# A change to a kernel

A Trainium2 kernel in raw Bass. Each change is traced through the code before it is run; then its result is given, and at the end why.

## The inputs

From the reference program:

~~~python
kernel_name = 'mk_flamingo_gated_d2_seqx_r8_786ae6'
~~~

The reference program's inputs, by name, type and shape:

~~~text
x: float32 [16, 56, 128]
ctx_1024: float32 [16, 1500, 128]
mask_BxS2_ff1: float32 [16, 1500]
mask_BxS2_if1: int32 [16, 1500]
g_xattn: float32 [2]
g_ffn: float32 [2]
L0_xattn_wq: float32 [128, 128]
L0_xattn_wk: float32 [128, 128]
L0_xattn_wv: float32 [128, 128]
L0_xattn_ln_gamma: float32 [128]
L0_xattn_ln_beta: float32 [128]
L0_xattn_dense_w: float32 [128, 128]
L0_xattn_dense_b: float32 [128]
L0_ffn_w_gate: float32 [512, 128]
L0_ffn_w_up: float32 [512, 128]
L0_ffn_w_down: float32 [128, 512]
L1_xattn_W_q: float32 [128, 128]
L1_xattn_b_q: float32 [128]
L1_xattn_W_k: float32 [128, 128]
L1_xattn_b_k: float32 [128]
L1_xattn_W_v: float32 [128, 128]
L1_xattn_b_v: float32 [128]
L1_xattn_W_o: float32 [128, 128]
L1_xattn_b_o: float32 [128]
L1_ffn_gate_w: float32 [8, 128]
L1_ffn_w1: float32 [512, 8, 128]
L1_ffn_b1: float32 [8, 512]
L1_ffn_w2: float32 [128, 8, 512]
L1_ffn_b2: float32 [8, 128]
~~~

## The kernel

This version passes the check below. Parts that the changes do not touch are left out, as marked.

~~~python
from contextlib import ExitStack
import concourse.bass as bass
from concourse import mybir
ALU = mybir.AluOpType
ACT = mybir.ActivationFunctionType
AX = mybir.AxisListType
F32 = mybir.dt.float32
BF16 = mybir.dt.bfloat16
I32 = mybir.dt.int32
B, S, D = 16, 56, 128
S2 = 1500
H, DK = 16, 8
T, TK = 12, 125
GT, NG = 4, 3
NT = B // 2
HALF = 64
ND = B * S // 128
COLS = NT * 128
INNER = 512
FC = INNER // 128
E = 8
HQ = H * S
HQ2 = HQ // 2
CH = HQ // 128
KC = 3
KCW = S2 // KC
PAIRW = 2 * S
PW = 32
NPAIR = H // 2
SLOTS = 2 * NG
KVW = D + H
EPS_LN, EPS_IN = 1e-5, 1e-6
ROUND = 12582912.0
SCALE = 1.0 / float(DK) ** 0.5
KEY_PART = (0, 0, 0, 1, 1, 2)
QUERY_PART = (0, 1, 2, 0, 1, 0)
STACK = len(KEY_PART)
ROWS = 2 * DK
ONES = STACK * ROWS
KSW = NPAIR * S2 + 128 - TK
MXS = [f"MX{n}" for n in range(CH * KC)]
PLACES = [["MX0", "MX1", "V0"], ["MX2", "MX3", "MX4"], ["DEN", None, "V1"], ["MX5", "MX6", "V2"],
          ["MX7", "WO", "K0"], ["MX8", "MX9", "MX10"], ["MX11", "MX12", "K1"], ["MX13", "MX14", "MX15"],
          ["MX16", "MX17", "K2"], ["MX18", "MX19", "MX20"], [None, None, None], ["SH", None, None]]
ALL = [u for places in PLACES for u in places if u]
ENDS = ["DEN", "WO"]
EARLY = ["K0", "K1", "K2", "V0", "V1", "V2", "K0'", "K1'", "K2'"]
REST_LATER = 3
def kind(unit):
    return "side" if unit[0] in "KV" else "aux"
def units(w, of=None):
    if not isinstance(w, int):
        now = ALL
    elif w < 0:
        now = EARLY + MXS + ["SH"]
    elif w >= B - 1:
        now = ENDS
    else:
        now = [u for u in ALL if not (w == 0 and u in ENDS) and not (w == B - 2 and u[0] == "K")]
    return [u for u in now if of is None or kind(u) == of]
def count_at(w, unit):
    k = kind(unit)
    n = units(w, k).index(unit)
    if isinstance(w, int):
        return 0, n + sum(len(units(j, k)) for j in range(-1, w))
    each = len(units(w, k))
    return each, n + len(units(-1, k)) + len(units(0, k)) - each
def filled(w, unit):
    m, c = count_at(w, unit)
    return c + 1 if m == 0 else w * m + (c + 1)
def bank_of(w, unit):
    return 6 if kind(unit) == "side" else 4 + count_at(w, unit)[1] % 2
def free_of(w, unit):
    return "side_free" if kind(unit) == "side" else f"aux_free{bank_of(w, unit)}"
def emptied(w, unit):
    m, c = count_at(w, unit)
    if kind(unit) == "aux":
        m, c = m // 2, c // 2
    return c + 1 if m == 0 else w * m + (c + 1)
def loads(b, par, n=1):
    return 8 * n * b + (16 - 8 * par) * n
def in_pairs(eng, body, pairs):
    body(0)
    with eng.Fori(1, pairs - 1) as i:
        body(i)
    body(pairs - 1)
def build(nc, xh, ctxT, m0, m1, gates, rows, bq, bk, wkv0, wq0, dense0, wg0, wu0, wd0, wq1, wk1, wv1, wo1,
          gatew, w1, b1, w2, b2, bv, ident_in, hmask_in, hmask1_in, pmask_in,
          den_sel_in, rank_in, out):
    with ExitStack() as ctx:
        def sb(name, shape, dt=F32):
            return ctx.enter_context(nc.sbuf_tensor(name, shape, dt))
        sems = {}
        def sem(name):
            if name not in sems:
                sems[name] = ctx.enter_context(nc.semaphore(name))
            return sems[name]
# ... lines 98 to 110 left out
        hmask = sb("hmask", [128, H])
# ... lines 112 to 120 left out
        row = sb("row", [128, 4, D])
        GAMMA, BETA, DENSE_B, B_O = range(4)
# ... lines 123 to 135 left out
        em2 = sb("em2", [128, B * T])
# ... lines 137 to 144 left out
        kvall = sb("kvall", [128, B, KVW])
# ... lines 146 to 148 left out
        rk = sb("rk", [128, 2, GT, 2])
        wv = sb("wv", [128, 2, GT])
        arena = sb("arena", [128, 8240])
        KN = arena[:, 0:3072].rearrange("p (s t d) -> p s t d", s=6, t=GT)
        VN = arena[:, 3072:6192].rearrange("p (s t d) -> p s t d", s=6, t=GT)
        SQ = arena[:, 6192:8240].rearrange("p (s n) -> p s n", s=2)
# ... lines 155 to 173 left out
        KP = [[sb(f"KP{n}_{k}", [128, S2], BF16) for k in range(3)] for n in range(2)]
        krest = kvall[:, :, :].rearrange("p b n -> p (b n)")[:, 0:S2]
        QP = [wgub[:].rearrange("p k n -> p (k n)"), xqb[:].rearrange("p t d -> p (t d)"), xqT[:]]
        QD = [[sb(f"QD{n}_{k}", [128, 2, S], BF16) for k in range(3)] for n in range(2)]
        KS = [sb("KS0", [128, KSW], BF16)[:], arena[:, 0:KSW // 2 + 1].bitcast(BF16)[:, 0:KSW]]
        QS = [sb(f"QS{n}", [128, HQ], BF16) for n in range(2)]
        Qb = [sb(f"Qb{n}", [128, H, S], BF16) for n in range(2)]
        Vp = [sb(f"Vp{n}", [128, T, NPAIR, PW]) for n in range(2)]
        P = [sb(f"P{n}", [128, HQ]) for n in range(2)]
        mx = sb("mx", [128, CH, KC])
        mneg = sb("mneg", [128, CH], BF16)
        O = sb("O", [128, 2 * PAIRW])
# ... lines 186 to 201 left out
        ps = ctx.enter_context(nc.psum_tensor("ps", [128, 8, 512], F32))
        ps2 = ps[:, :, :].rearrange("p b n -> p (b n)")
        def bank4(k):
            return ps2[:, 512 * k:512 * k + 1024].rearrange("p (t d) -> p t d", t=NT)
        mixed = nc.dram_tensor("mixed", (B, H * S, DK), F32, kind="Internal").ap()
        x_flat = nc.dram_tensor("x_flat", (B * S, D), F32, kind="Internal").ap()
        pg_flat = nc.dram_tensor("pg_flat", (B * S, E), F32, kind="Internal").ap()
        block = ctx.enter_context(nc.Block())
        def bc(ap, n, shape):
            return ap.unsqueeze(n).broadcast_to(shape)
        @block.sync
        def _(sp):
            sp.dma_start(x[:], xh).then_inc(sem("x_in"), 16)
            sp.dma_start(ident[:], ident_in).then_inc(sem("x_in"), 16)
            sp.dma_start(wkv[:], wkv0).then_inc(sem("wkv_in"), 16)
            sp.dma_start(row[:], rows).then_inc(sem("setup_in"), 16)
            sp.dma_start(wq0_sb[:], wq0).then_inc(sem("setup_in"), 16)
            sp.dma_start(em[0:TK, :], m0).then_inc(sem("setup_in"), 16)
            sp.dma_start(hmask[:], hmask_in).then_inc(sem("setup_in"), 16)
            sp.dma_start(gate_sb[:], gates).then_inc(sem("setup_in"), 16)
            def load_ctx0(b, par, wait):
                if wait:
                    sp.wait_ge(sem("y_ready"), NG * (b - 1))
                sp.dma_start(cT[par][:], ctxT[:, bass.ds(b * S2, S2)]).then_inc(sem(f"ctx0_in{par}"), 16)
            def pair0(i):
                for par in range(2):
                    load_ctx0(2 * i + par, par, not (isinstance(i, int) and i == 0))
# ... lines 229 to 237 left out
            for par in range(2):
                sp.wait_ge(sem("y_ready"), NG * (B - 1 + par))
                sp.dma_start(cT[par][:], ctxT[:, S2 * par:S2 * par + S2]).then_inc(sem(f"ctx1_in{par}"), 16)
            sp.wait_ge(sem("att0_ready"), 1)
# ... lines 242 to 251 left out
            def load_ctx1(w, par):
                sp.wait_ge(sem("side_ready"), filled(w - 1, "V2"))
                sp.dma_start(cT[par][:], ctxT[:, bass.ds((w + 2) * S2, S2)]).then_inc(sem(f"ctx1_in{par}"), 16)
            def stack(b, par, first_pair):
                if not first_pair:
                    sp.wait_ge(sem("sc_ready"), T * (b - 1))
                sp.wait_ge(sem("kp3_ready"), b + 1)
                for j, part in enumerate(KEY_PART):
                    sp.dma_start(KS[par][ROWS * j:ROWS * j + ROWS, 0:NPAIR * S2].rearrange("r (p n) -> r p n", p=NPAIR),
                                 KP[par][part][:]).then_inc(sem(f"stacked{par}"), 16)
                sp.wait_ge(sem("q_ready"), b + 1)
                for j, part in enumerate(QUERY_PART):
                    sp.dma_start(QS[par][ROWS * j:ROWS * j + ROWS, :].rearrange("r (p n) -> r p n", p=NPAIR),
                                 QD[par][part][:].rearrange("p k s -> p (k s)")).then_inc(sem(f"stacked{par}"), 16)
            def pair1(i):
                fixed = isinstance(i, int)
                for par in range(2):
                    w = 2 * i + par
                    if not (fixed and w + 2 >= B):
                        load_ctx1(w, par)
                    if not (fixed and w == B - 1):
                        if fixed and w == 0:
                            sp.wait_ge(sem("ks1_ready"), 1)
                        stack(w + 1, 1 - par, fixed and w == 0)
            stack(0, 0, True)
            in_pairs(sp, pair1, B // 2)
            def experts(i):
                for par in range(2):
                    e = 2 * i + par
                    first = isinstance(i, int) and i == 0
                    if not first:
                        sp.wait_ge(sem("h_ready"), 8 * (e - 1))
                    sp.dma_start(w1_sb[par], w1[:, bass.ds(e * INNER, INNER)]).then_inc(sem(f"w1_in{par}"), 16)
                    sp.dma_start(b1_sb[par][:], b1[:, bass.ds(e * FC, FC)]).then_inc(sem(f"b1_in{par}"), 16)
                    if not first:
                        sp.wait_ge(sem("down_ready"), 2 * (e - 1))
                    sp.dma_start(w2_sb[par], w2[:, bass.ds(e * INNER, INNER)]).then_inc(sem(f"w2_in{par}"), 16)
            experts(0)
            for ready, count, src, flat, dst, name in (("ln_done", 3, x, x_flat, xd, "xd"),
# ... lines 291 to 303 left out
        LATE = 18 * 16
        @block.tensor
        def _(pe):
            def transpose_tiles(src, bank, done):
                for t in range(NT):
                    ins = nc.tensor.transpose(bank4(bank)[:, t, :], src[:, t, :], ident[:])
                    if t % 4 == 3:
                        ins.then_inc(sem(done), 1)
            def project_tiles(lhs, ready, w, bank, done):
                for t in range(NT):
                    if t % 4 == 0:
                        pe.wait_ge(sem(ready), t // 4 + 1)
                    ins = nc.tensor.matmul(bank4(bank)[:, t, :], lhs[:, 128 * t:128 * t + 128], w,
                                           start=True, stop=True)
                ins.then_inc(sem(done), 1)
# ... lines 319 to 323 left out
            def y_group(b, par, g, first):
# ... lines 325 to 332 left out
                else:
                    pe.wait_ge(sem("kn_ready"), n - 2)
                    pe.wait_ge(sem("vn_ready"), n - 2)
                for t in range(GT):
                    c0 = (GT * g + t) * TK
                    ins = nc.tensor.matmul(ps2[0:TK, 1024 * g + 256 * t:1024 * g + 256 * t + 256],
                                           cT[par][:, c0:c0 + TK], wkv[:].rearrange("p k d -> p (k d)"),
                                           start=True, stop=True)
                ins.then_inc(sem("y_ready"), 1)
            def kv_group(b, par, g, first):
                n = NG * b + g
                if g == 0 and not first:
                    pe.wait_ge(sem("kv_read"), b - 1)
                pe.wait_ge(sem("kp_ready"), n + 1)
                pe.wait_ge(sem("vn_ready"), n + 1)
                pe.wait_ge(sem("emc_ready"), n + 1)
                s6 = NG * par + g
                for t in range(GT):
                    ins = nc.tensor.matmul(ps[:, 6 + par, 0:D + 2], KN[0:TK, s6, t, :], VN[0:TK, s6, t, :],
                                           start=(g == 0 and t == 0), stop=(g == NG - 1 and t == GT - 1))
                ins.then_inc(sem("kv_done"), 1)
            pe.sem_inc(sem("kv_done"), SLOTS)
            y_group(0, 0, 0, True)
            pe.wait_ge(sem("q0_ready"), 1)
            transpose_tiles(t0, 4, "q0T_ps")
            for g in range(1, NG):
                y_group(0, 0, g, True)
            def pair(i):
                first = isinstance(i, int) and i == 0
                last = isinstance(i, int) and i == B // 2 - 1
                for g in range(NG):
                    y_group(2 * i + 1, 1, g, False)
                    kv_group(2 * i, 0, g, first)
                for g in range(NG):
                    if not last:
                        y_group(2 * i + 2, 0, g, False)
                    kv_group(2 * i + 1, 1, g, first)
            in_pairs(pe, pair, B // 2)
            def fill(w, unit, b, par):
# ... lines 372 to 383 left out
                elif unit[0] == "V":
                    g = int(unit[1])
                    for t in range(GT):
                        c0 = (GT * g + t) * TK
                        ins = nc.tensor.matmul(ps[0:TK, bank, 128 * t:128 * t + 128], cT[par][:, c0:c0 + TK],
                                               wv1_sb[:], start=True, stop=True)
                elif unit[:2] == "MX":
# ... lines 391 to 397 left out
                elif unit == "SH":
                    pe.wait_ge(sem("mneg_ready"), b + 1)
                    for c in range(CH):
                        for k in range(2):
                            lo, hi = max(128 * c, HQ2 * k), min(128 * c + 128, HQ2 * k + HQ2)
                            if lo < hi:
                                r = ONES - 32 * k
# ... lines 405 to 419 left out
            for b in range(B):
                t, r = b // 2, HALF * (b % 2)
                ins = nc.tensor.matmul(ps[r:r + HALF, t // 3, KVW * (t % 3):KVW * (t % 3) + KVW],
                                       qT[:, HALF * b:HALF * b + HALF], kvall[:, b, :], start=True, stop=True)
            ins.then_inc(sem("nd_ready"), 1)
            pe.wait_ge(sem("wabs_ready"), 1)
# ... lines 426 to 473 left out
            def scores(b, par, t, k, first):
# ... lines 475 to 480 left out
                for p in range(4 * k, 4 * k + 4):
                    c0 = S2 * p + TK * t
                    ins = nc.tensor.matmul(ps[:, 2 * (t % 2) + k, PAIRW * (p % 4):PAIRW * (p % 4) + PAIRW],
                                           KS[par][:, c0:c0 + 128], QS[par][:, PAIRW * p:PAIRW * p + PAIRW],
                                           start=True, stop=True)
                if k == 1:
                    ins.then_inc(sem("sc_ready"), 1)
            def weigh(b, par, t, first):
                n = b * T + t
                pe.wait_ge(sem("p_ready"), n + 1)
                if t == 0 and not (first and par == 0):
                    pe.wait_ge(sem("o_ready"), b)
                for p in range(NPAIR):
                    r, c = PW * (p % 4), PAIRW * (p // 4)
                    ins = nc.tensor.matmul(ps[r:r + PW, 7, c:c + PAIRW], Vp[par][0:TK, t, p, :],
                                           P[t % 2][0:TK, PAIRW * p:PAIRW * p + PAIRW],
                                           start=(t == 0 and p < 4), stop=(t == T - 1), skip_group_check=True)
                ins.then_inc(sem("pv_done"), 1)
            def window(w, par, first_pair):
                def unit_at(t, place):
                    unit = PLACES[t][place]
                    if unit in units(w):
                        b = w - 1 if unit in ENDS else w + 2 if unit[0] == "K" else w + 1
                        fill(w, unit, b, par if unit[0] == "K" else 1 - par)
                first = first_pair and par == 0
                for t in range(T):
                    scores(w, par, t, 0, first)
# ... lines 508 to 510 left out
                    if t > 0:
                        weigh(w, par, t - 1, first_pair)
                    elif not first:
                        weigh(w - 1, 1 - par, T - 1, first_pair)
                    unit_at(t, 2)
            pe.wait_ge(sem("filled"), 1)
            for unit in MXS + ["SH"]:
                fill(-1, unit, 0, 0)
            def pair1(i):
                fixed = isinstance(i, int)
                for par in range(2):
                    window(2 * i + par, par, fixed and i == 0)
# ... lines 523 to 534 left out
            def up(e, par, first):
                pe.wait_ge(sem(f"w1_in{par}"), loads(e, par))
                xv = xT[:].rearrange("p (b q) -> p b q", q=HALF)
                for c in range(FC):
                    for k in range(2):
                        u = 2 * c + k
                        if not (first and u < 4):
                            pe.wait_ge(sem("h_ready"), 8 * e + u - 3)
                        nc.tensor.matmul(ps[:, u % 4, 0:8 * S], w1_sb[par][:, 128 * c:128 * c + 128],
                                         xv[:, 8 * k:8 * k + 8, 0:S], start=True, stop=True).then_inc(sem("up_ps"), 1)
# ... lines 545 to 557 left out
            def second_biases():
                pe.wait_ge(sem("pgd_in"), 16)
                pe.wait_ge(sem("pg_ready"), 1)
                nc.tensor.transpose(ps[0:ND * E, 7, 0:128], pgd[:].rearrange("p t e -> p (t e)"),
                                    ident[:]).then_inc(sem("pgT_ps"), 1)
                pe.wait_ge(sem("pgT_ready"), 1)
                for k in range(2):
                    ins = nc.tensor.matmul(ps[:, 6 + k, 0:128 * min(4, ND - 4 * k)], pgT[:], b2_sb[:, 4 * k:min(ND, 4 * k + 4), :],
                                           start=True, stop=True)
                ins.then_inc(sem("b2_ps"), 1)
            up(0, 0, True)
            def pair2(i):
                fixed = isinstance(i, int)
                first, last = fixed and i == 0, fixed and i == E // 2 - 1
                up(2 * i + 1, 1, False)
                if first:
                    second_biases()
                down(2 * i, 0, first)
                if not last:
                    up(2 * i + 2, 0, False)
                if first:
                    pe.wait_ge(sem("b2_done"), 1)
                down(2 * i + 1, 1, first)
            in_pairs(pe, pair2, E // 2)
        @block.scalar
        def _(act):
            def ln_std(n, eps):
                act.wait_ge(sem("ln_var"), n)
                nc.scalar.activation(sd[:], mv[:, :, 1], ACT.Sqrt, bias=eps[:]).then_inc(sem("ln_std"), 1)
            def copy_halves(dst, bank, done, ready):
                for k in range(2):
                    act.wait_ge(sem(done), k + 1)
                    nc.scalar.copy(dst[:, 512 * k:512 * k + 512], ps[:, bank + k, :]).then_inc(sem(ready), 1)
            act.wait_ge(sem("setup_done"), 1)
            ln_std(1, eps_ln)
            copy_halves(xT, 0, "xT0_ps", "xT0_ready")
            ln_std(2, eps_in)
            copy_halves(qT, 4, "q0T_ps", "q0T_ready")
            def square(b, par, g, first_pair):
                n, k = NG * b + g, NG * par + g
                act.wait_ge(sem("y_ready"), n + 1)
                if not (first_pair and k < 2):
                    act.wait_ge(sem("ss_ready"), n - 1)
                nc.scalar.activation(SQ[0:TK, k % 2, :], ps2[0:TK, 1024 * g:1024 * g + 1024], ACT.Square,
                                     scale=float(D) ** -0.5).then_inc(sem("sq_ready"), 1)
            def deviation(n, k):
                act.wait_ge(sem("ss_ready"), n + 1)
                nc.scalar.activation(sdk[0:TK, k % 2, :], ss[0:TK, k % 2, :], ACT.Sqrt,
                                     bias=eps_in[0:TK, :]).then_inc(sem("sdk_ready"), 1)
            def values(n, k):
                act.wait_ge(sem("kn_ready"), n + 1)
                act.wait_ge(sem("kv_done"), n + 1)
                for t in range(GT):
                    c0 = 1024 * (k % NG) + 256 * t + D
                    ins = nc.scalar.activation(VN[0:TK, k, t, 0:D], ps2[0:TK, c0:c0 + D], ACT.Copy,
                                               scale=wv[0:TK, k % 2, t:t + 1])
                ins.then_inc(sem("vn_ready"), 1)
            def pair(i):
                first = isinstance(i, int) and i == 0
                for par in range(2):
                    for g in range(NG):
                        k = NG * par + g
                        n = NG * (2 * i + par) + g
                        square(2 * i + par, par, g, first)
                        if not (first and k < 1):
                            values(n - 1, (k - 1) % SLOTS)
                        deviation(n, k)
            in_pairs(act, pair, B // 2)
            values(NG * B - 1, SLOTS - 1)
            act.wait_ge(sem("setup_in"), 80)
            nc.scalar.activation(th[:], gate_sb[:], ACT.Tanh).then_inc(sem("th_ready"), 1)
            def values1(w, g, b, par):
                act.wait_ge(sem("side_ready"), filled(w, f"V{g}"))
                if g == 0 and not (isinstance(b, int) and b < 2):
                    act.wait_ge(sem("pv_done"), T * (b - 1))
                nc.scalar.copy(Vp[par][0:TK, GT * g:GT * g + GT, :, 1:1 + 2 * DK],
                               ps[0:TK, bank_of(w, f"V{g}"), :].rearrange("p (t j d) -> p t j d", t=GT, j=NPAIR)
                               ).then_inc(sem("side_free"), 1)
            def key_part1(w, unit, b, par):
                k = int(unit[1])
                act.wait_ge(sem("side_ready"), filled(w, unit))
                nc.scalar.activation(KP[par][0][:, KCW * k:KCW * k + KCW], ps[:, bank_of(w, unit), 0:KCW],
                                     ACT.Identity, bias=bk_sb[:]).then_inc(sem("kp1_ready"), 1)
            def key_part2(w, prime, b, par):
                act.wait_ge(sem("side_free"), emptied(w, "K2" + prime))
                nc.scalar.copy(KP[par][1][:], krest).then_inc(sem("kp2_ready"), 1)
            act.wait_ge(sem("filled"), 1)
            for unit in EARLY[0:3]:
                key_part1(-1, unit, 0, 0)
            key_part2(-1, "", 0, 0)
            copy_halves(xT, 4, "attT_ps", "attT_ready")
# ... lines 649 to 676 left out
            def exponentials(b, par, t, first):
                n = b * T + t
                act.wait_ge(sem("sc_ready"), n + 1)
                if not (first and t < 2):
                    act.wait_ge(sem("pv_done"), n - 1)
                act.wait_ge(sem("kb_ready"), 1)
                src = ps[0:TK, 2 * (t % 2):2 * (t % 2) + 2, 0:HQ2]
                nc.scalar.activation(P[t % 2][0:TK, :].rearrange("p (k n) -> p k n", k=2), src, ACT.Exp,
                                     scale=kscale[0:TK, bass.ds(n, 1)],
                                     bias=kbias[0:TK, bass.ds(n, 1)]).then_inc(sem("p_ready"), 1)
            def take_sums(b):
                act.wait_ge(sem("pv_done"), T * (b + 1))
                if not (isinstance(b, int) and b == 0):
                    act.wait_ge(sem("on_ready"), b)
                nc.scalar.copy(O[:], ps[:, 7, 0:2 * PAIRW]).then_inc(sem("o_ready"), 1)
# ... lines 692 to 707 left out
                        elif unit[0] == "K":
                            key_part1(w, unit, w + 2, par)
            in_pairs(act, pair1, B // 2)
            take_sums(B - 1)
            ln_std(6, eps_ln)
            copy_halves(xT, 0, "xT2_ps", "xT2_ready")
            act.wait_ge(sem("logit_ready"), 1)
            nc.scalar.activation(pr[:], pr[:], ACT.Exp).then_inc(sem("pexp_ready"), 1)
            def inner(e, par, first_pair):
                act.wait_ge(sem(f"b1_in{par}"), loads(e, par))
                for u in range(8):
                    c, k = divmod(u, 2)
                    act.wait_ge(sem("up_ps"), 8 * e + u + 1)
                    if u == 0 and not first_pair:
                        act.wait_ge(sem("down_ready"), 2 * (e - 1))
                    nc.scalar.activation(hT[:, par, c, 8 * S * k:8 * S * k + 8 * S], ps[:, u % 4, 0:8 * S],
                                         ACT.Gelu_apprx_tanh,
                                         bias=b1_sb[par][:, c:c + 1]).then_inc(sem("h_ready"), 1)
            def pair2(i):
                for par in range(2):
                    inner(2 * i + par, par, isinstance(i, int) and i == 0)
            in_pairs(act, pair2, E // 2)
        @block.gpsimd
        def _(pool):
            for n in range(2):
                nc.gpsimd.memset(Vp[n][:], 0.0)
            for n in range(2):
                nc.gpsimd.memset(QS[n][:], 0.0)
            nc.gpsimd.memset(KS[0], 1.0).then_inc(sem("zeroed"), 1)
            pool.wait_ge(sem("zeroed"), 1)
            for n in range(2):
                ins = nc.gpsimd.memset(Vp[n][:, :, :, 0:1], 1.0)
            ins.then_inc(sem("filled"), 1)
            def keys(b, par, g, first):
                n, k = NG * b + g, NG * par + g
                pool.wait_ge(sem("kv_done"), n + 1)
                pool.wait_ge(sem("em_ready"), 1)
                nc.gpsimd.tensor_copy(VN[0:TK, k, :, D:D + 2],
                                      emcat[0:TK, bass.ds(b * T + GT * g, GT), :]).then_inc(sem("emc_ready"), 1)
                pool.wait_ge(sem("kn_ready"), n + 1)
                kn = KN[0:TK, k, :, :]
                nc.gpsimd.tensor_tensor(kn, kn, bc(row[0:TK, GAMMA, :], 1, [TK, GT, D]),
                                        ALU.mult).then_inc(sem("kg_ready"), 1)
                pool.wait_ge(sem("kg_ready"), n + 1)
                nc.gpsimd.tensor_tensor(kn, kn, bc(row[0:TK, BETA, :], 1, [TK, GT, D]),
                                        ALU.add).then_inc(sem("kb0_ready"), 1)
            def pair(i):
                for par in range(2):
                    for g in range(NG):
                        keys(2 * i + par, par, g, isinstance(i, int) and i == 0)
            in_pairs(pool, pair, B // 2)
            def key_part3(b, par):
                pool.wait_ge(sem("kp2_ready"), b + 1)
                nc.gpsimd.tensor_tensor(KP[par][2][:], krest, KP[par][1][:], ALU.subtract).then_inc(sem("kp3_ready"), 1)
            def queries(b, par, first_pair):
                if not first_pair:
                    pool.wait_ge(sem("aux_ready"), filled(b - 3, MXS[-1]))
                    pool.wait_ge(sem(f"stacked{par}"), loads(b - 2, par, 2 * STACK))
                nc.gpsimd.tensor_tensor(Qb[par][:], bc(QP[0][:, bass.ds(b * HALF, S)], 1, [128, H, S]),
                                        bc(hmask1[:], 2, [128, H, S]), ALU.mult).then_inc(sem("qb_ready"), 1)
                pool.wait_ge(sem("qp_ready"), 1)
                for k in range(3):
                    ins = nc.gpsimd.tensor_tensor(QD[par][k][:], bc(QP[k][:, bass.ds(b * HALF, S)], 1, [128, 2, S]),
                                                  bc(pmask[:], 2, [128, 2, S]), ALU.mult)
                ins.then_inc(sem("q_ready"), 1)
            key_part3(0, 0)
            pool.wait_ge(sem("hqT_ps"), NT)
            pool.wait_ge(sem("hq_ready"), NT)
            nc.gpsimd.memset(KS[1], 1.0).then_inc(sem("ks1_ready"), 1)
            pool.wait_ge(sem("qp1_ready"), 1)
            for b in range(2):
                queries(b, b, True)
            key_part3(1, 1)
            def pair1(i):
                for par in range(2):
                    b = 2 * i + par + 2
                    queries(b, par, False)
                    key_part3(b, par)
            pair1(0)
            with pool.Fori(1, B // 2 - 1) as i:
                pair1(i)
        @block.vector
        def _(dve):
            v = nc.vector
            steps = [0]
            def step(ins):
                steps[0] += 1
                ins.then_inc(sem("dve_step"), 1)
                dve.wait_ge(sem("dve_step"), steps[0])
            def layernorm(n, src, dst, signal=None):
                for t in range(NT):
                    ins = v.bn_stats(stats[:, t, :], src[:, t, :])
# ... lines 800 to 809 left out
                    ins.then_inc(sem(signal), 1)
                else:
                    step(ins)
            def rows_of(k):
                return bc(row[:, k, :], 1, [128, NT, D])
            v.memset(onesf[:], 1.0)
            v.memset(eps_ln[:], EPS_LN)
            v.memset(eps_in[:], EPS_IN)
            v.memset(att[:], 0.0).then_inc(sem("setup_done"), 1)
            dve.wait_ge(sem("x_in"), 32)
            layernorm(1, x, xn, "ln_done")
            step(v.tensor_copy(identb[:], ident[:]))
            dve.wait_ge(sem("wkv_in"), 16)
            step(v.tensor_reduce(wkv_mean[:], wkv[:], AX.X, ALU.add, negate=True))
            step(v.tensor_scalar(wkv_mean[:], wkv_mean[:], 1.0 / D, None, ALU.mult))
            for k in range(2):
                ins = v.tensor_scalar(wkv[:, k, :], wkv[:, k, :], wkv_mean[:, k:k + 1], None, ALU.add)
            ins.then_inc(sem("wkv_ready"), 1)
            dve.wait_ge(sem("setup_in"), 80)
            step(v.tensor_tensor(em2[0:TK, :], em[0:TK, :], em[0:TK, :], ALU.mult))
            v.tensor_copy(emcat[0:TK, :, 0], em2[0:TK, :])
            v.tensor_copy(emcat[0:TK, :, 1], em[0:TK, :]).then_inc(sem("em_ready"), 1)
            hm3 = bc(hmask[:], 2, [128, H, DK])
            v.tensor_tensor(gmask[:].rearrange("p (h d) -> p h d", h=H),
                            row[:, GAMMA, :].rearrange("p (h d) -> p h d", h=H), hm3, ALU.mult)
            step(v.tensor_tensor(bmask[:].rearrange("p (h d) -> p h d", h=H),
                                 row[:, BETA, :].rearrange("p (h d) -> p h d", h=H), hm3, ALU.mult))
            dve.wait_ge(sem("q0_ps"), 1)
            layernorm(2, bank4(2), t0)
            step(v.tensor_tensor(t0[:], t0[:], rows_of(GAMMA), ALU.mult))
            step(v.tensor_tensor(t0[:], t0[:], rows_of(BETA), ALU.add))
            v.tensor_scalar(t0[:], t0[:], 0.0, EPS_IN, ALU.max, ALU.add).then_inc(sem("q0_ready"), 1)
            def norms(n, k):
                dve.wait_ge(sem("sq_ready"), n + 1)
                v.tensor_reduce(ss[0:TK, k % 2, :], SQ[0:TK, k % 2, :].rearrange("p (j d) -> p j d", d=D),
                                AX.X, ALU.add).then_inc(sem("ss_ready"), 1)
            def keys(b, n, k, first_pair):
                g = k % NG
                dve.wait_ge(sem("sdk_ready"), n + 1)
                r = rk[0:TK, k % 2, :, :]
                v.reciprocal(r.rearrange("p t j -> p (t j)"), sdk[0:TK, k % 2, :]).then_inc(sem("rk_ready"), 1)
                dve.wait_ge(sem("rk_ready"), n + 1)
                if not (first_pair and k < 2):
                    dve.wait_ge(sem("vn_ready"), n - 1)
                v.tensor_tensor(wv[0:TK, k % 2, :], r[:, :, 1], em2[0:TK, bass.ds(b * T + GT * g, GT)],
                                ALU.mult)
                dve.wait_ge(sem("kv_done"), n + 1)
                y = ps2[0:TK, 1024 * g:1024 * g + 1024].rearrange("p (t n) -> p t n", t=GT)[:, :, 0:D]
                v.tensor_tensor(KN[0:TK, k, :, :], y, bc(r[:, :, 0], 2, [TK, GT, D]),
                                ALU.mult).then_inc(sem("kn_ready"), 1)
            def relu(n, k):
                dve.wait_ge(sem("kb0_ready"), n + 1)
                kn = KN[0:TK, k, :, :]
                v.tensor_scalar(kn, kn, 0.0, EPS_IN, ALU.max, ALU.add).then_inc(sem("kp_ready"), 1)
            def state(b, par):
                dve.wait_ge(sem("kv_done"), NG * (b + 1) + SLOTS)
                kv = ps[:, 6 + par, :]
                v.tensor_tensor(kvtmp[:, par, :], kv[:, 0:D], gmask[:], ALU.mult).then_inc(sem("kvt_ready"), 1)
                v.tensor_scalar(kvall[:, bass.ds(b, 1), D:KVW], hmask[:].unsqueeze(1), kv[:, D + 1:D + 2], None,
                                ALU.mult)
                dve.wait_ge(sem("kvt_ready"), b + 1)
                v.scalar_tensor_tensor(kvall[:, bass.ds(b, 1), 0:D], bmask[:].unsqueeze(1), kv[:, D:D + 1],
                                       kvtmp[:, par, :].unsqueeze(1), ALU.mult, ALU.add).then_inc(sem("kv_read"), 1)
            def pair(i):
                first = isinstance(i, int) and i == 0
                for par in range(2):
                    b = 2 * i + par
                    for g in range(NG):
                        n, k = NG * b + g, NG * par + g
                        norms(n, k)
                        if not (first and k < 2):
                            relu(n - 2, (k - 2) % SLOTS)
                        if g == 0 and not first:
                            state(b - 2, par)
                        keys(b, n, k, first)
            in_pairs(dve, pair, B // 2)
            last = NG * B - 1
            relu(last - 1, SLOTS - 2)
            relu(last, SLOTS - 1)
            state(B - 2, 0)
            state(B - 1, 1)
            dve.wait_ge(sem("nd_ready"), 1)
            def nd(t):
                return ps[:, t // 3, KVW * (t % 3):KVW * (t % 3) + KVW]
            for t in range(NT):
                ins = v.tensor_scalar(xn[:, t, 0:H], nd(t)[:, D:KVW], EPS_IN, None, ALU.add)
            step(ins)
            step(v.reciprocal(xn[:, :, H:2 * H], xn[:, :, 0:H]))
            for t in range(NT):
                ins = v.tensor_tensor(att[:, t, :].rearrange("p (h d) -> p h d", h=H),
                                      nd(t)[:, 0:D].rearrange("p (h d) -> p h d", h=H),
                                      bc(xn[:, t, H:2 * H], 2, [128, H, DK]), ALU.mult)
            ins.then_inc(sem("att0_ready"), 1)
            def key_rest(w, unit, b, par):
                k = int(unit[1])
                dve.wait_ge(sem("kp1_ready"), KC * b + k + 1)
                if k == 0 and not (isinstance(b, int) and b == 0):
                    dve.wait_ge(sem("kp3_ready"), b)
                cols = slice(KCW * k, KCW * k + KCW)
                v.scalar_tensor_tensor(krest[:, cols], ps[:, bank_of(w, unit), 0:KCW], bk_sb[:], KP[par][0][:, cols],
                                       ALU.add, ALU.subtract).then_inc(sem("side_free"), 1)
            dve.wait_ge(sem("late_in"), LATE)
            v.tensor_reduce(wabs[:, 0:2], wgu[:], AX.X, ALU.add, apply_absolute_value=True)
            v.tensor_reduce(wabs[:, 2:3], wdn[:].rearrange("p c n -> p (c n)"), AX.X, ALU.add,
                            apply_absolute_value=True).then_inc(sem("wabs_ready"), 1)
            step(v.tensor_scalar(keep[0:TK, :], mi[0:TK, :], 0.0, None, ALU.not_equal))
            v.tensor_reduce(kept[0:TK, :], keep[0:TK, :].rearrange("p (b t) -> p b t", b=B), AX.X,
                            ALU.max).then_inc(sem("kept_ready"), 1)
            dve.wait_ge(sem("kept_ps"), 1)
            step(v.tensor_scalar(anykept[:], ps[:, 0, 0:B], 0.0, 1e9, ALU.is_gt, ALU.mult))
            v.tensor_scalar(kscale[0:TK, :], keep[0:TK, :], SCALE, None, ALU.mult)
            step(v.tensor_scalar(keep[0:TK, :], keep[0:TK, :], 1.0, None, ALU.subtract))
            v.tensor_tensor(kbias[0:TK, :].rearrange("p (b t) -> p b t", b=B),
                            keep[0:TK, :].rearrange("p (b t) -> p b t", b=B),
                            bc(anykept[0:TK, :], 2, [TK, B, T]), ALU.mult).then_inc(sem("kb_ready"), 1)
            for unit in EARLY[0:3]:
                key_rest(-1, unit, 0, 0)
            dve.wait_ge(sem("wsum_ps"), 1)
            step(v.tensor_scalar(wmean[:], ps[:, 3, 0:3], 1.0 / (INNER * D), 1e-5, ALU.mult, ALU.max))
            step(v.reciprocal(wscale[:], wmean[:]))
            for k in range(2):
                v.tensor_scalar(wgu[:, k, :], wgu[:, k, :], wscale[:, k:k + 1], ROUND, ALU.mult, ALU.add)
            step(v.tensor_scalar(wdn[:], wdn[:], wscale[:, 2:3], ROUND, ALU.mult, ALU.add))
            v.tensor_scalar(wgu[:], wgu[:], ROUND, -1.0, ALU.subtract, ALU.max)
            step(v.tensor_scalar(wdn[:], wdn[:], ROUND, -1.0, ALU.subtract, ALU.max))
            v.tensor_scalar(wgub[:], wgu[:], 1.0, None, ALU.min)
            v.tensor_scalar(wdnb[:], wdn[:], 1.0, None, ALU.min).then_inc(sem("wq_ready"), 1)
            dve.wait_ge(sem("th_ready"), 1)
            v.tensor_scalar(gmask[:], row[:, GAMMA, :], th[:, 0:1], None, ALU.mult)
            step(v.tensor_scalar(bmask[:], row[:, BETA, :], th[:, 0:1], None, ALU.mult))
            step(v.tensor_tensor(x[:], x[:], bc(bmask[:], 1, [128, NT, D]), ALU.add))
            dve.wait_ge(sem("dense_ps"), 1)
            step(v.tensor_tensor(t0[:], bank4(1), rows_of(DENSE_B), ALU.add))
            for t in range(NT):
                ins = v.bn_stats(stats[:, t, :], t0[:, t, :])
# ... lines 945 to 954 left out
            for t in range(NT):
                ins = v.scalar_tensor_tensor(x[:, t, :], t0[:, t, :], rstd[:, t:t + 1], x[:, t, :], ALU.mult, ALU.add)
            step(ins)
            def steps_of():
                step(v.tensor_scalar(amax[:], amax[:], 1e-5, None, ALU.max))
                step(v.reciprocal(qs[:], amax[:]))
                v.tensor_scalar(qs[:], qs[:], 127.0, None, ALU.mult)
                step(v.tensor_scalar(amax[:], amax[:], 1.0 / 127.0, None, ALU.mult))
            layernorm(4, x, xn)
            step(v.tensor_reduce(amax[:], xn[:], AX.X, ALU.max, apply_absolute_value=True))
            steps_of()
            for t in range(NT):
                ins = v.tensor_scalar(t0[:, t, :], xn[:, t, :], qs[:, t:t + 1], ROUND, ALU.mult, ALU.add)
            step(ins)
            v.tensor_scalar(xqb[:], t0[:], ROUND, None, ALU.subtract).then_inc(sem("xq_ready"), 1)
            v.tensor_scalar(cg[:], amax[:], wmean[:, 0:1], None, ALU.mult)
            v.tensor_scalar(cu[:], amax[:], wmean[:, 1:2], None, ALU.mult).then_inc(sem("cgu_ready"), 1)
            key_rest(-1, EARLY[6], 1, 1)
            for t in range(NT + 1):
# ... lines 974 to 979 left out
                if t > 0:
                    dve.wait_ge(sem("hid_ready"), t)
                    ins = v.tensor_reduce(amax[:, t - 1:t], hid[:, t - 1, :], AX.X, ALU.max, apply_absolute_value=True)
            step(ins)
            steps_of()
            for t in range(NT + 1):
                if t < NT:
                    v.tensor_scalar(hid[:, t, :], hid[:, t, :], qs[:, t:t + 1], ROUND, ALU.mult,
                                    ALU.add).then_inc(sem("hr_ready"), 1)
                if t > 0:
                    dve.wait_ge(sem("hr_ready"), t)
                    v.tensor_scalar(hqb[:, t - 1, :], hid[:, t - 1, :], ROUND, None,
                                    ALU.subtract).then_inc(sem("hq_ready"), 1)
            step(v.tensor_scalar(cd[:], amax[:], wmean[:, 2:3], th[:, 2:3], ALU.mult, ALU.mult))
            key_rest(-1, EARLY[7], 1, 1)
            dve.wait_ge(sem("ffn_ps"), 1)
            for t in range(NT):
                ins = v.scalar_tensor_tensor(x[:, t, :], bank4(0)[:, t, :], cd[:, t:t + 1], x[:, t, :],
                                             ALU.mult, ALU.add)
            step(ins)
            layernorm(5, x, xn, "ln_done")
            key_rest(-1, EARLY[8], 1, 1)
            step(v.tensor_scalar(bmask[:], row[:, B_O, :], th[:, 1:2], None, ALU.mult))
            step(v.tensor_tensor(x[:], x[:], bc(bmask[:], 1, [128, NT, D]), ALU.add))
            dve.wait_ge(sem("q1T_ready"), 2)
            v.tensor_copy(QP[0], qT[:]).then_inc(sem("qp1_ready"), 1)
# ... lines 1006 to 1009 left out
            def empty(w, unit, b, par):
                bank = bank_of(w, unit)
                dve.wait_ge(sem("aux_ready"), filled(w, unit))
                if unit[:2] == "MX":
                    c, k = divmod(int(unit[2:]), KC)
                    if c == 0 and k == 0 and not (isinstance(b, int) and b == 0):
                        dve.wait_ge(sem("mneg_ready"), b)
                    ins = v.tensor_reduce(mx[:, c, k:k + 1], ps[:, bank, 0:KCW], AX.X, ALU.max)
                elif unit == "SH":
                    if not (isinstance(b, int) and b < 2):
# ... lines 1020 to 1026 left out
                else:
                    dst = att[HALF * par:HALF * par + S, bass.ds(b // 2, 1), :]
                    ins = v.tensor_copy(dst, ps[HALF * par:HALF * par + S, bank, 0:D].unsqueeze(1))
                ins.then_inc(sem(free_of(w, unit)), 1)
                if unit == "DEN":
# ... lines 1032 to 1034 left out
                    on3 = On[:].rearrange("p (c n) -> p c n", c=2)
                    v.tensor_tensor(on3, on3, bc(bv_sb[:], 2, [128, 2, PAIRW]), ALU.add).then_inc(sem("on_ready"), 1)
            def maxima(w):
                for unit in MXS[-2:]:
                    dve.wait_ge(sem(free_of(w, unit)), emptied(w, unit))
                v.tensor_reduce(mneg[:], mx[:], AX.X, ALU.max, negate=True).then_inc(sem("mneg_ready"), 1)
            def window(w, par):
                todo = [unit for unit in units(w) if unit[0] != "V"]
# ... lines 1043 to 1059 left out
            def pair1(i):
                for par in range(2):
                    window(2 * i + par, par)
            in_pairs(dve, pair1, B // 2)
            def residual(tiles):
                step(v.scalar_tensor_tensor(x[:, tiles, :], att[:, tiles, :], th[:, 1:2], x[:, tiles, :],
                                            ALU.mult, ALU.add))
                for t in range(tiles.start, tiles.stop):
                    ins = v.bn_stats(stats[:, t, :], x[:, t, :])
                step(ins)
                for t in range(tiles.start, tiles.stop):
                    ins = v.bn_aggr(mv[:, t, :], stats[:, t, :])
                return ins
# ... lines 1073 to 1087 left out
            full3 = [128, NT, E]
            step(v.tensor_reduce(pm[:], lg, AX.X, ALU.max))
            v.tensor_tensor(pr[:], lg, bc(pm[:], 2, full3), ALU.subtract).then_inc(sem("logit_ready"), 1)
            dve.wait_ge(sem("pexp_ready"), 1)
            step(v.tensor_reduce(pd[:], pr[:], AX.X, ALU.add))
            step(v.reciprocal(pd[:], pd[:]))
            step(v.tensor_tensor(pr[:], pr[:], bc(pd[:], 2, full3), ALU.mult))
            step(v.tensor_copy(pc[:], pr[:]))
            for k in range(2):
                step(v.tensor_reduce(pm[:], pc[:], AX.X, ALU.max))
                step(v.tensor_tensor(ph[:], pc[:], bc(pm[:], 2, full3), ALU.is_equal))
                step(v.tensor_tensor(ph[:], ph[:], rank[:], ALU.mult))
                step(v.tensor_reduce(pm[:], ph[:], AX.X, ALU.max))
                step(v.tensor_tensor(ph[:], rank[:], bc(pm[:], 2, full3), ALU.is_equal))
                if k == 0:
                    step(v.tensor_copy(pg[:], ph[:]))
                    step(v.scalar_tensor_tensor(pc[:], ph[:], -2.0, pc[:], ALU.mult, ALU.add))
            step(v.tensor_tensor(pg[:], pg[:], ph[:], ALU.add))
            step(v.tensor_tensor(pg[:], pg[:], pr[:], ALU.mult))
            v.tensor_scalar(pg[:], pg[:], th[:, 3:4], None, ALU.mult).then_inc(sem("pg_ready"), 1)
            dve.wait_ge(sem("pgT_ps"), 1)
            v.tensor_copy(pgT[:], ps[0:ND * E, 7, 0:128]).then_inc(sem("pgT_ready"), 1)
            dve.wait_ge(sem("b2_ps"), 1)
            dve.wait_ge(sem("xd_in"), 16)
            dve.wait_ge(sem("pgd_in"), 16)
            v.tensor_tensor(xd, xd, bank4(6)[:, 0:ND, :], ALU.add).then_inc(sem("b2_done"), 1)
            def add_expert(e, par, first_pair):
                for k in range(2):
                    dve.wait_ge(sem("down_ready"), 2 * e + k + 1)
                    if first_pair and par == 0:
                        dve.wait_ge(sem("b2_done"), 1)
                    else:
                        dve.wait_ge(sem("moe_done"), 2 * e + k - 1)
                    for t in range(min(4, ND - 4 * k)):
                        ins = v.scalar_tensor_tensor(xd[:, 4 * k + t, :], ps[:, 4 + 2 * par + k, 128 * t:128 * t + 128],
                                                     pgd[:, 4 * k + t, bass.ds(e, 1)], xd[:, 4 * k + t, :],
                                                     ALU.mult, ALU.add)
                    ins.then_inc(sem("moe_done"), 1)
            def pair2(i):
                for par in range(2):
                    add_expert(2 * i + par, par, isinstance(i, int) and i == 0)
            in_pairs(dve, pair2, E // 2)
def _layout(v):
# ... lines 1131 to 1136 left out
    def rep(a):
        return np.broadcast_to(a, (128,) + a.shape)
    wo = np.zeros((4, PW, 2, 2, D), f)
    woT = v["L1_xattn_W_o"].T.reshape(2, 4, 2, DK, D)
# ... lines 1141 to 1185 left out
def kernel(**inputs):
    import numpy as np
    import concourse.bacc as bacc
    from concourse.bass_utils import run_bass_kernel_spmd
    laid = {n: np.ascontiguousarray(a) for n, a in _layout({k: np.asarray(a) for k, a in inputs.items()}).items()}
    nc = bacc.Bacc("TRN2", target_bir_lowering=False, num_devices=1)
    args = {n: nc.dram_tensor(n + "_dram", a.shape, mybir.dt.from_np(a.dtype), kind="ExternalInput").ap()
            for n, a in laid.items()}
    out = nc.dram_tensor("out_dram", (B, S, D), F32, kind="ExternalOutput").ap()
    build(nc, out=out, **args)
    r = run_bass_kernel_spmd(nc, [{n + "_dram": a for n, a in laid.items()}], core_ids=[0])
    return r.results[0]["out_dram"]
~~~

## The check

Each version is built for the chip and then run in the instruction-level simulator with its race detector on. The run must end, and the outputs must be finite and agree with the reference within bounds. A version can fail by a data race, a semaphore race, a deadlock, NaN or inf, wrong values, a read of memory that it has not written, or a refusal by the build. The simulator fills memory that was never written with NaN and refuses most reads of bytes that still belong to an earlier tile.

## Change 1, to the kernel above

~~~diff
--- before.py
+++ after.py
@@ -606,6 +606,7 @@
                                      bias=eps_in[0:TK, :]).then_inc(sem("sdk_ready"), 1)
             def values(n, k):
                 act.wait_ge(sem("kn_ready"), n + 1)
+                act.wait_ge(sem("wv_ready"), n + 1)
                 act.wait_ge(sem("kv_done"), n + 1)
                 for t in range(GT):
                     c0 = 1024 * (k % NG) + 256 * t + D
@@ -744,13 +745,18 @@
                 pool.wait_ge(sem("em_ready"), 1)
                 nc.gpsimd.tensor_copy(VN[0:TK, k, :, D:D + 2],
                                       emcat[0:TK, bass.ds(b * T + GT * g, GT), :]).then_inc(sem("emc_ready"), 1)
+                pool.wait_ge(sem("rk_ready"), n + 1)
+                if not (first and k < 2):
+                    pool.wait_ge(sem("vn_ready"), n - 1)
+                nc.gpsimd.tensor_tensor(wv[0:TK, k % 2, :], rk[0:TK, k % 2, :, 1],
+                                        em2[0:TK, bass.ds(b * T + GT * g, GT)], ALU.mult).then_inc(sem("wv_ready"), 1)
                 pool.wait_ge(sem("kn_ready"), n + 1)
                 kn = KN[0:TK, k, :, :]
-                nc.gpsimd.tensor_tensor(kn, kn, bc(row[0:TK, GAMMA, :], 1, [TK, GT, D]),
-                                        ALU.mult).then_inc(sem("kg_ready"), 1)
-                pool.wait_ge(sem("kg_ready"), n + 1)
                 nc.gpsimd.tensor_tensor(kn, kn, bc(row[0:TK, BETA, :], 1, [TK, GT, D]),
                                         ALU.add).then_inc(sem("kb0_ready"), 1)
+                pool.wait_ge(sem("em_ready"), 1)
+                pool.wait_ge(sem("kb0_ready"), n + 1)
+                nc.gpsimd.tensor_scalar(kn, kn, 0.0, EPS_IN, ALU.max, ALU.add).then_inc(sem("kp_ready"), 1)
             def pair(i):
                 for par in range(2):
                     for g in range(NG):
@@ -846,27 +852,23 @@
             def keys(b, n, k, first_pair):
                 g = k % NG
                 dve.wait_ge(sem("sdk_ready"), n + 1)
+                if not (first_pair and k < 2):
+                    dve.wait_ge(sem("wv_ready"), n - 1)
                 r = rk[0:TK, k % 2, :, :]
                 v.reciprocal(r.rearrange("p t j -> p (t j)"), sdk[0:TK, k % 2, :]).then_inc(sem("rk_ready"), 1)
                 dve.wait_ge(sem("rk_ready"), n + 1)
-                if not (first_pair and k < 2):
-                    dve.wait_ge(sem("vn_ready"), n - 1)
-                v.tensor_tensor(wv[0:TK, k % 2, :], r[:, :, 1], em2[0:TK, bass.ds(b * T + GT * g, GT)],
-                                ALU.mult)
                 dve.wait_ge(sem("kv_done"), n + 1)
-                y = ps2[0:TK, 1024 * g:1024 * g + 1024].rearrange("p (t n) -> p t n", t=GT)[:, :, 0:D]
-                v.tensor_tensor(KN[0:TK, k, :, :], y, bc(r[:, :, 0], 2, [TK, GT, D]),
-                                ALU.mult).then_inc(sem("kn_ready"), 1)
-            def relu(n, k):
-                dve.wait_ge(sem("kb0_ready"), n + 1)
-                kn = KN[0:TK, k, :, :]
-                v.tensor_scalar(kn, kn, 0.0, EPS_IN, ALU.max, ALU.add).then_inc(sem("kp_ready"), 1)
+                for t in range(GT):
+                    c0 = 1024 * g + 256 * t
+                    ins = v.scalar_tensor_tensor(KN[0:TK, k, t, :], ps2[0:TK, c0:c0 + D], r[:, t, 0:1],
+                                                 row[0:TK, GAMMA, :], ALU.mult, ALU.mult)
+                ins.then_inc(sem("kn_ready"), 1)
             def state(b, par):
                 dve.wait_ge(sem("kv_done"), NG * (b + 1) + SLOTS)
                 kv = ps[:, 6 + par, :]
                 v.tensor_tensor(kvtmp[:, par, :], kv[:, 0:D], gmask[:], ALU.mult).then_inc(sem("kvt_ready"), 1)
-                v.tensor_scalar(kvall[:, bass.ds(b, 1), D:KVW], hmask[:].unsqueeze(1), kv[:, D + 1:D + 2], None,
-                                ALU.mult)
+                v.tensor_tensor(kvall[:, bass.ds(b, 1), D:KVW], hmask[:].unsqueeze(1),
+                                kv[:, D + 1:D + 2].unsqueeze(1).broadcast_to([128, 1, H]), ALU.mult)
                 dve.wait_ge(sem("kvt_ready"), b + 1)
                 v.scalar_tensor_tensor(kvall[:, bass.ds(b, 1), 0:D], bmask[:].unsqueeze(1), kv[:, D:D + 1],
                                        kvtmp[:, par, :].unsqueeze(1), ALU.mult, ALU.add).then_inc(sem("kv_read"), 1)
@@ -877,15 +879,10 @@
                     for g in range(NG):
                         n, k = NG * b + g, NG * par + g
                         norms(n, k)
-                        if not (first and k < 2):
-                            relu(n - 2, (k - 2) % SLOTS)
                         if g == 0 and not first:
                             state(b - 2, par)
                         keys(b, n, k, first)
             in_pairs(dve, pair, B // 2)
-            last = NG * B - 1
-            relu(last - 1, SLOTS - 2)
-            relu(last, SLOTS - 1)
             state(B - 2, 0)
             state(B - 1, 1)
             dve.wait_ge(sem("nd_ready"), 1)
~~~

### Trace

1. Hunks in diff order.
 - ACT `values`: adds a wait `wv_ready >= n + 1`.
 - Pool `keys`: adds waits on `rk_ready` and `vn_ready`, and a `tensor_tensor` writing `wv[0:TK, k % 2, :]` from `rk` and `em2`, incrementing `wv_ready`. The GAMMA multiply and `kg_ready` go. After the BETA add comes a `tensor_scalar` max/add on `kn`, incrementing `kp_ready`.
 - DVE `keys`: adds a wait `wv_ready >= n - 1`. The `wv` product and its `vn_ready` wait go. The `KN` product becomes four `scalar_tensor_tensor` calls with `row` GAMMA, and the last one increments `kn_ready`.
 - DVE `relu` is removed.
 - DVE `state`: the `kvall` denominator write becomes a `tensor_tensor` with a broadcast PSUM column.
 - DVE `pair` and tail: the `relu` calls go.

2. Does ACT read `wv` after its write? `values(n, k)` waits `wv_ready >= n + 1`. Pool increments it once per group, starting from zero, so n=0 needs 1, n=7 needs 8 and n=47 needs 48. There are 16*3 = 48 groups, so the last wait can be met. Only Pool increments this semaphore. The slot agrees: Pool uses `k % 2`, and `values(n - 1, (k - 1) % SLOTS)` uses the same parity because SLOTS is 6.

3. Does Pool overwrite `wv` while ACT reads it? Slot parity repeats after two groups. Pool at n waits `vn_ready >= n - 1`, which is `values(n-2)` finished. The skip is `first and k < 2`, with `first` passed by Pool's own `pair`. At i=0 par=1, k is 3..5, so the wait is present. At n=6, k=0, `first` is false and the wait is for 5, so `values(4)` is done. This closes.

4. Inputs of the Pool product. `rk` comes from the DVE reciprocal, ordered by `rk_ready >= n + 1`. `em2` is written under `step(...)`, so it has completed before DVE issues the copy that increments `em_ready`, and Pool waits `em_ready >= 1` at the head of `keys`. Shapes: `rk[0:TK, k % 2, :, 1]` is [125,4] with step 2, `wv` is [125,4], and the `em2` slice at `b * T + GT * g` is [125,4], ending at 192 for b=15, g=2. `em2` has 16*12 = 192 columns. All are SBUF, which GpSimd may access.

5. Is `rk` overwritten before Pool reads it? DVE at n writes the slot of n-2 and now waits `wv_ready >= n - 1`, which is Pool's product for n-2. At n=2 it waits for 1, at n=24 for 23, at n=47 for 46. DVE's own readers of the n-2 slot, the four `KN` writes, precede in its queue. They also precede `kn_ready` n-1, which `values(n-2)` waited for before `deviation(n-1)` and `deviation(n)`, so `sdk_ready >= n + 1` proves them finished.

6. The new `KN` write. `ins` after the loop is the t=3 instruction. VectorE is strict FIFO, so its increment follows the other three. Operands: in0 is `ps2[0:TK, c0:c0 + D]`, 128 columns in bank 2g or 2g+1; the scalar is `r[:, t, 0:1]`, [125,1] in SBUF; in1 is `row` GAMMA, [125,128] in SBUF. There is one PSUM tensor input and every start partition is 0. Max c0 is 1024*2+768 = 2816, whose slice ends at 2944 within 3072. The same-engine read of `rk` stays behind `dve.wait_ge(sem("rk_ready"), n + 1)`. `row` landed before DVE passed `setup_in` 80, because all five setup loads count into that total.

7. PSUM bank overlap between ACT and DVE on the y banks: `square(n)` finishes before DVE's read via `sq_ready` and later `sdk_ready`. `values(n)` starts after `kn_ready >= n + 1`, now the last of the four reads. ACT `square(n+1)` is on the next g's banks. PE returns to these banks only after `kn_ready` and `vn_ready` reach n'-2 for n'=n+3, which is n+1. No same-bank pair is left unordered.

8. Pool's in-place chain on `kn`: the BETA add follows `kn_ready >= n + 1`. The max/add follows `kb0_ready >= n + 1`, incremented by that add, so even the Q7 core-crossing warning is met. The old `kg_ready` wait ordered multiply and add; with the multiply gone there is nothing left for it to order. The preceding Pool instruction writes `wv`, disjoint from `kn`. The value is max(y*rk*gamma + beta, 0) + eps, the old formula with the gamma multiply moved.

9. `kp_ready`: all `relu` increments leave, and Pool gives 48. `kv_group` waits n+1 for the matching group. PE sees finished data, since the increment sits on the max/add itself. Reuse of `KN` at n+6: DVE waits `kv_done >= n + 7`. The initial 6 plus groups 0..n gives n+7, so PE has read the slot.

10. Which orders did the removed DVE waits carry? `relu` waited `kb0_ready`, protecting its own read. `ss[k % 2]` is rewritten by `norms(n)` after `deviation(n-2)`, closed by `sdk_ready >= n` in `keys(n-1)`. `sdk` is rewritten by `deviation(n)` after ACT waited `kn_ready >= n`, past reciprocal n-2. The DVE `vn_ready` wait guarded `wv` only, and that moved with the write.

11. Is there a cycle? Take n=24. DVE `keys(24)` needs `deviation(24)`, which sits behind `values(23)`. That needs Pool's product 23, which needs `rk_ready` 24 from DVE `keys(23)` and `vn_ready` 22 from `values(21)`. Both are earlier. `square(24)` needs y group 24, and PE places `kv_group` 20 just before it. That needs Pool's `kp_ready` 21 and `values(20)`. DVE `state(6)` at n=24 waits `kv_done >= 27`, which is kv group 20 finished; `norms(24)` before it already relied on y group 24. Pool 20 needs `rk_ready` 21 and `kn_ready` 21, both before DVE reaches 24. Every edge goes backwards.

12. First trips and end. At n=0 Pool's `kv_done >= 1` is met by `pe.sem_inc(..., SLOTS)`, and DVE `keys(0)` skips `wv_ready`. ACT runs `values(0)` after `square(1)`, and y group 1 is issued after the q0 transpose, whose source DVE finishes before its loop. At the end `values(47)` needs `kn_ready` 48 and `wv_ready` 48. Pool's product 47 needs `vn_ready` 46, from `values(45)`. `state(14)` waits 51 and `state(15)` 54; 48+6 = 54. Part of `y_group` is left out; its printed branch is unchanged.

13. `state`: `kv[:, D + 1:D + 2].unsqueeze(1).broadcast_to([128, 1, H])` is a step-0 read of one PSUM column. `hmask[:].unsqueeze(1)` is [128,1,16], and the output is [128,1,16]. There is one PSUM input and partition starts match, so the product is unchanged. Bank 6+par is rewritten only after `kv_read`, whose incrementing instruction is later in the FIFO.

14. Arena reuse: Pool's `KS[1]` memset follows `hqT_ps`, downstream of PE's kv groups, which required `kp_ready` 48 and `vn_ready` 48. The DMA loads after `att0_ready` follow `nd_ready` likewise. Pool's last `KN` write is therefore before either. The extra `em_ready >= 1` wait is already satisfied.

15. Builder legality: GpSimd `tensor_scalar` with two immediates over an fp32 SBUF [125,4,128] tile is elementwise work with no PSUM operand. The Trainium skill does not say that this form is disallowed, and the printed operands meet the memory rules. This leaves a small uncertainty.

16. Weighing: no fault follows from any step. The riskiest new access is Pool reading `rk` while DVE recycles its two slots, closed by `dve.wait_ge(sem("wv_ready"), n - 1)`, with the matching `wv` reuse closed by Pool's `vn_ready >= n - 1`. The forecast is a pass.

Verdict before the run: it passes the check (chance of passing: 91 in 100).

### Result

The version passed the check. It also gave the right result on a Trainium2 chip.

## Why change 1 passed

A near version failed with a data race:

~~~text
PsumBankConflict: PSUM bank conflict (core 0): Activation READ(ps) and the earlier DVE READ(ps) both use PSUM bank 0, partitions 0-31, and nothing orders them: the earlier instruction is DVE instruction #71 and engine Activation is only synchronized with DVE instructions through #69.
[cut]
~~~

From that version to this one:

~~~diff
--- before.py
+++ after.py
@@ -606,4 +606,5 @@
                                      bias=eps_in[0:TK, :]).then_inc(sem("sdk_ready"), 1)
             def values(n, k):
+                act.wait_ge(sem("kn_ready"), n + 1)
                 act.wait_ge(sem("wv_ready"), n + 1)
                 act.wait_ge(sem("kv_done"), n + 1)
~~~

The easiest place to break is ACT's `values`. It reads columns `c0:c0 + D` of the y banks, and DVE's four `scalar_tensor_tensor` calls read the lower columns of the same banks.

In the kernel before the change, DVE wrote both `wv` and `KN`, so `kn_ready` covered both. Now Pool writes `wv`, and `wv_ready >= n + 1` only proves Pool's product, hence the DVE reciprocal behind `rk_ready`. It says nothing of the later `KN` reads.

The kept line `act.wait_ge(sem("kn_ready"), n + 1)` holds ACT until the t=3 call has completed.

The near version lacks exactly that line. Its message names an Activation READ and DVE READ of `ps`, bank 0, with ACT synchronized only through #69 while the reader is #71. Likely #69 is the reciprocal, #71 one of the `KN` calls with g=0, and the ACT reader a `values` activation.

The deciding rule is in the Trainium skill's PSUM page: ScalarE and VectorE may not access one bank and quadrant at once, reads against reads and disjoint columns included. The message enforces it. The near version on a chip: not run.

The trace in hindsight. Step 7 decided it: "`values(n)` starts after `kn_ready >= n + 1`, now the last of the four reads" is the order whose loss the near version shows. The recounts hold: 48 groups, `em2` ending at 192, `kv_done` reaching 54, `state(6)` waiting for 27 with kv group 20. Step 16 ranked the `rk` and `wv` slot reuse as riskiest, while the near run failed on the shared bank; both are closed. The result settles the doubt of step 15 about the Pool `tensor_scalar`, and the build accepted the broadcast PSUM column of step 13. Step 12 leaned on the partly omitted `y_group`, and step 14 on omitted lines around the DMA loads.

To carry over. When a product moves from VectorE to GpSimd and gets its own semaphore, check whether the consumer's old wait also kept ScalarE and VectorE reads of one PSUM bank apart; the new semaphore may cover the data but not the bank.
